# A change to a kernel

A Trainium2 kernel in Tile. Each change is traced through the code before it is run; then its result is given, and at the end why.

## The inputs

From the reference program:

~~~python
kernel_name = 'mk_recurrent_d1_jaxref_r4_34a3f0'
def setup_inputs(seed: int=0):
    np.random.seed(seed)
    _w = jnp.asarray
    def _L0_attn_setup():
        import jax, jax.numpy as jnp
        import numpy as np
        EPS = 1e-06
        def _l2_norm(t):
            inv = 1.0 / jnp.linalg.norm(t, ord=2, axis=-2)
            return t * inv[:, None, :]
        key = jax.random.key(seed)
        ks = jax.random.split(key, 8)
        B, C, D = (16, 512, 256)
        s = 1.0 / np.sqrt(D)
        return {'x': jax.random.normal(ks[0], (B, C, D), dtype=jnp.float32), 'Wq': jax.random.normal(ks[1], (D, D), dtype=jnp.float32) * s, 'bq': jnp.zeros((D,), dtype=jnp.float32), 'Wk': jax.random.normal(ks[2], (D, D), dtype=jnp.float32) * s, 'bk': jnp.zeros((D,), dtype=jnp.float32), 'Wv': jax.random.normal(ks[3], (D, D), dtype=jnp.float32) * s, 'bv': jnp.zeros((D,), dtype=jnp.float32), 'gamma': jax.random.normal(ks[4], (1,), dtype=jnp.float32) * 0.1}
    _L0_attn_in = _L0_attn_setup()
    def _L0_ffn_setup():
        import jax, jax.numpy as jnp
        import numpy as np
        BLOCK = 16
        _GRID = jnp.array([0.0, 0.5, 1.0, 1.5, 2.0, 3.0, 4.0, 6.0], dtype=jnp.float32)
        _MID = jnp.array([0.25, 0.75, 1.25, 1.75, 2.5, 3.5, 5.0], dtype=jnp.float32)
        def fp4_quant_dequant(x):
            shape = x.shape
            xb = x.reshape(shape[:-1] + (shape[-1] // BLOCK, BLOCK))
            scale = jnp.max(jnp.abs(xb), axis=-1, keepdims=True) / 6.0
            scale = jnp.maximum(scale, jnp.float32(1e-12))
            xn = xb / scale
            idx = jnp.searchsorted(_MID, jnp.abs(xn))
            q = _GRID[idx] * jnp.sign(xn) * scale
            return q.reshape(shape)
        def fp4_linear(x, w):
            xq = fp4_quant_dequant(x)
            wq = fp4_quant_dequant(w)
            return jnp.einsum('bsk,nk->bsn', xq, wq)
        key = jax.random.key(seed)
        k1, k2, k3, k4 = jax.random.split(key, 4)
        H, I = (256, 704)
        x = jax.random.normal(k1, (4, 1024, H), dtype=jnp.float32)
        w_gate = jax.random.normal(k2, (I, H), dtype=jnp.float32) * 0.02
        w_up = jax.random.normal(k3, (I, H), dtype=jnp.float32) * 0.02
        w_down = jax.random.normal(k4, (H, I), dtype=jnp.float32) * 0.02
        return {'x': x, 'w_gate': w_gate, 'w_up': w_up, 'w_down': w_down}
    _L0_ffn_in = _L0_ffn_setup()
    _d = {'L0_attn_x': _L0_attn_in['x'], 'L0_attn_Wq': _L0_attn_in['Wq'], 'L0_attn_bq': _L0_attn_in['bq'], 'L0_attn_Wk': _L0_attn_in['Wk'], 'L0_attn_bk': _L0_attn_in['bk'], 'L0_attn_Wv': _L0_attn_in['Wv'], 'L0_attn_bv': _L0_attn_in['bv'], 'L0_attn_gamma': _L0_attn_in['gamma'], 'L0_ffn_w_gate': _L0_ffn_in['w_gate'], 'L0_ffn_w_up': _L0_ffn_in['w_up'], 'L0_ffn_w_down': _L0_ffn_in['w_down']}
    _x0 = _d['L0_attn_x']
    _d['L0_attn_x'] = jax.random.normal(jax.random.fold_in(jax.random.key(seed), 1), (4, 2048, 256), dtype=_x0.dtype)
    del _x0
    return _d
~~~

## The kernel

This version passes the check below.

~~~python
from contextlib import ExitStack
import concourse.bass as bass
import concourse.tile as tile
from concourse import mybir
from concourse.masks import make_identity
from concourse._compat import with_exitstack
F32 = mybir.dt.float32
BF16 = mybir.dt.bfloat16
AF = mybir.ActivationFunctionType
ALU = mybir.AluOpType
AX = mybir.AxisListType
LN_EPS = 1e-5
ATT_EPS = 1e-6
MIN_SCALE = 1e-12
BLK = 16
MIDS = [(0.25, 1.0), (0.75, 1.0), (1.25, 1.0), (1.75, 1.0), (2.5, 2.0), (3.5, 2.0), (5.0, 4.0)]
@with_exitstack
def kernel_body(
    ctx: ExitStack,
    tc: tile.TileContext,
    x: bass.AP,
    wq: bass.AP,
    bq: bass.AP,
    wk: bass.AP,
    bk: bass.AP,
    wv: bass.AP,
    bv: bass.AP,
    gamma: bass.AP,
    w_gate: bass.AP,
    w_up: bass.AP,
    w_down: bass.AP,
    out: bass.AP,
):
    nc = tc.nc
    B, C, L = x.shape
    FF = w_gate.shape[0]
    P = 128
    T = 2
    GT = T * P
    NG = C // GT
    KC = L // P
    NB = FF // 64
    NIC = (FF + P - 1) // P
    const = ctx.enter_context(tc.tile_pool(name="const", bufs=1))
    wide = ctx.enter_context(tc.tile_pool(name="wide", bufs=2))
    small = ctx.enter_context(tc.tile_pool(name="small", bufs=3))
    roll = ctx.enter_context(tc.tile_pool(name="roll", bufs=NG + 3))
    xin = ctx.enter_context(tc.tile_pool(name="xin", bufs=2 * NG))
    ps_tp = ctx.enter_context(tc.tile_pool(name="ps_tp", bufs=2, space=bass.MemoryType.PSUM))
    ps_gu = ctx.enter_context(tc.tile_pool(name="ps_gu", bufs=2, space=bass.MemoryType.PSUM))
    ps_od = ctx.enter_context(tc.tile_pool(name="ps_od", bufs=2, space=bass.MemoryType.PSUM))
    ps_gr = ctx.enter_context(tc.tile_pool(name="ps_gr", bufs=1, space=bass.MemoryType.PSUM))
    setup_ctx = ExitStack()
    setup = setup_ctx.enter_context(tc.tile_pool(name="setup", bufs=1))
    def group_of(t: bass.AP, b: int, g: int) -> bass.AP:
        return t[b, g * GT : (g + 1) * GT, :].rearrange("(p t) d -> p t d", t=T)
    x_sb = {}
    def load_x(b: int):
        for g in range(NG):
            xt = xin.tile([P, T, L], F32, tag="x", name=f"x_{b}_{g}")
            nc.sync.dma_start(xt, group_of(x, b, g))
            x_sb[b, g] = xt
    load_x(0)
    wgu_n = setup.tile([P, NB, L], F32, tag="wgu_n", name="wgu_n")
    nc.scalar.dma_start(wgu_n[0:64], w_gate.rearrange("(j p) k -> p j k", p=64))
    nc.scalar.dma_start(wgu_n[64:128], w_up.rearrange("(j p) k -> p j k", p=64))
    wd_n = setup.tile([P, KC, FF], F32, tag="wd_n", name="wd_n")
    nc.scalar.dma_start(wd_n, w_down.rearrange("(t p) i -> p t i", p=P))
    wqk_n = setup.tile([P, 2, KC, L], F32, tag="wqk_n", name="wqk_n")
    nc.scalar.dma_start(wqk_n[:, 0], wq.rearrange("(t p) k -> p t k", p=P))
    nc.scalar.dma_start(wqk_n[:, 1], wk.rearrange("(t p) k -> p t k", p=P))
    wv_sb = const.tile([P, KC, L], F32, tag="wv", name="wv_sb")
    nc.scalar.dma_start(wv_sb, wv.rearrange("(t p) k -> p t k", p=P))
    bqk = const.tile([1, 2 * L], F32, tag="bqk", name="bqk")
    nc.scalar.dma_start(bqk[:, 0:L], bq.rearrange("(o n) -> o n", o=1))
    nc.scalar.dma_start(bqk[:, L : 2 * L], bk.rearrange("(o n) -> o n", o=1))
    bv_col = const.tile([P, KC], F32, tag="bv", name="bv_col")
    nc.scalar.dma_start(bv_col, bv.rearrange("(c p) -> p c", p=P))
    gam = const.tile([1, 1], F32, tag="gam", name="gam")
    nc.scalar.dma_start(gam, gamma.rearrange("(o n) -> o n", o=1))
    ident = const.tile([P, P], F32, tag="ident", name="ident")
    make_identity(nc, ident)
    ones = const.tile([P, P], F32, tag="ones", name="ones")
    nc.gpsimd.memset(ones, 1.0)
    count = const.tile([1, 1], F32, tag="count", name="count")
    nc.gpsimd.memset(count, float(C))
    def per_block(t: bass.AP, n: int) -> bass.AP:
        return t.unsqueeze(2).to_broadcast([P, n, BLK])
    def blocks(t: bass.AP) -> bass.AP:
        return t.rearrange("p (n k) -> p n k", k=BLK)
    def magnitudes(src: bass.AP, F: int, nm: str):
        n = F // BLK
        ab = wide.tile([P, F], F32, tag="ab", name=f"ab_{nm}")
        sg = wide.tile([P, F], BF16, tag="sg", name=f"sg_{nm}")
        shaped = ab, sg
        if len(src.shape) == 3:
            shaped = [t.rearrange("p (a d) -> p a d", d=src.shape[2]) for t in (ab, sg)]
        nc.scalar.activation(shaped[0], src, AF.Abs)
        nc.scalar.activation(shaped[1], src, AF.Sign)
        sc = small.tile([P, n], F32, tag="sc", name=f"sc_{nm}")
        nc.vector.tensor_reduce(sc, blocks(ab), AX.X, ALU.max)
        nc.vector.tensor_scalar(sc, sc, 1.0 / 6.0, MIN_SCALE, ALU.mult, ALU.max)
        half = small.tile([P, n], F32, tag="half", name=f"half_{nm}")
        nc.vector.tensor_scalar(half, sc, 0.5, None, ALU.mult)
        return ab, sg, sc, half
    def dequantized(dst: bass.AP, acc: bass.AP, sg: bass.AP, half: bass.AP, n: int):
        nc.vector.tensor_tensor(acc, acc, sg, ALU.mult)
        nc.vector.tensor_tensor(blocks(dst), blocks(acc), per_block(half, n), ALU.mult)
    def quantize(src: bass.AP, F: int, nm: str) -> bass.AP:
        n = F // BLK
        ab, sg, sc, half = magnitudes(src, F, nm)
        nc.vector.reciprocal(sc, sc)
        nc.vector.tensor_tensor(blocks(ab), blocks(ab), per_block(sc, n), ALU.mult)
        acc = wide.tile([P, F], BF16, tag="acc", name=f"acc_{nm}")
        for i, (mid, step) in enumerate(reversed(MIDS)):
            if i == 0:
                nc.vector.tensor_scalar(acc, ab, mid, step, ALU.is_gt, ALU.mult)
            elif step != 1.0:
                f = wide.tile([P, F], BF16, tag="f", name=f"f_{nm}_{i}")
                nc.vector.tensor_scalar(f, ab, mid, step, ALU.is_gt, ALU.mult)
                nc.vector.tensor_tensor(acc, acc, f, ALU.add)
            else:
                nc.vector.scalar_tensor_tensor(acc, ab, mid, acc, ALU.is_gt, ALU.add)
        dequantized(ab, acc, sg, half, n)
        return ab
    def quantize_weights(dst: bass.AP, src: bass.AP, F: int, nm: str):
        n = F // BLK
        ab, sg, sc, half = magnitudes(src, F, nm)
        acc = wide.tile([P, F], BF16, tag="acc", name=f"acc_{nm}")
        for i, (mid, step) in enumerate(MIDS):
            th = small.tile([P, n], F32, tag="th", name=f"th_{nm}_{i}")
            nc.vector.tensor_scalar(th, sc, mid, None, ALU.mult)
            f = acc if i == 0 else wide.tile([P, F], BF16, tag="f", name=f"f_{nm}_{i}")
            nc.vector.tensor_tensor(blocks(f), blocks(ab), per_block(th, n), ALU.is_gt)
            if i:
                nc.vector.scalar_tensor_tensor(acc, f, step, acc, ALU.mult, ALU.add)
        dequantized(dst, acc, sg, half, n)
    def inv_sqrt(dst: bass.AP, v: bass.AP, nm: str):
        shape = list(v.shape)
        y = small.tile(shape, F32, tag=f"isq_y{shape[0]}", name=f"isq_y_{nm}", bufs=1)
        r = small.tile(shape, F32, tag=f"isq_r{shape[0]}", name=f"isq_r_{nm}", bufs=1)
        nc.scalar.activation(y, v, AF.Sqrt)
        nc.vector.reciprocal(r, y)
        nc.vector.tensor_tensor(r, r, v, ALU.mult)
        nc.vector.tensor_tensor(y, y, r, ALU.add)
        nc.vector.tensor_scalar(y, y, 0.5, None, ALU.mult)
        nc.vector.reciprocal(dst, y)
    stats = {}
    def statistics(b: int):
        mv = small.tile([P, NG * T, 2], F32, tag="mv", name=f"mv_{b}", bufs=2)
        for g in range(NG):
            for t in range(T):
                st = small.tile([P, 6], F32, tag="bn", name=f"bn_{b}_{g}_{t}")
                nc.vector.bn_stats(st, x_sb[b, g][:, t, :])
                nc.vector.bn_aggr(mv[:, g * T + t, :], st)
        ve = small.tile([P, NG * T], F32, tag="ve", name=f"ve_{b}", bufs=2)
        nc.vector.tensor_scalar(ve, mv[:, :, 1], LN_EPS, None, ALU.add)
        rstd = small.tile([P, NG * T], F32, tag="rstd", name=f"rstd_{b}", bufs=2)
        inv_sqrt(rstd, ve, f"ln{b}")
        stats[b] = mv, rstd
    statistics(0)
    wgu = const.tile([P, KC, NB * P], F32, tag="wgu", name="wgu")
    for j0 in range(0, NB, 4):
        nb = min(4, NB - j0)
        wz = wide.tile([P, nb * L], F32, tag="h", name=f"wz_{j0}")
        quantize_weights(
            wz, wgu_n[:, j0 : j0 + nb, :].rearrange("p j k -> p (j k)"), nb * L, f"gu{j0}"
        )
        for c in range(KC):
            tp = ps_tp.tile([P, 512], F32, tag="tp", name=f"tp_gu{j0}_{c}")
            for j in range(nb):
                nc.tensor.transpose(
                    tp[:, j * P : (j + 1) * P], wz[:, j * L + c * P : j * L + (c + 1) * P], ident
                )
            nc.scalar.copy(wgu[:, c, j0 * P : (j0 + nb) * P], tp[:, : nb * P])
    wdt = const.tile([P, NIC, L], F32, tag="wdt", name="wdt")
    wdz = wide.tile([P, KC * FF], F32, tag="h", name="wdz")
    quantize_weights(wdz, wd_n.rearrange("p t i -> p (t i)"), KC * FF, "d")
    for ic in range(NIC):
        w = min(P, FF - ic * P)
        tp = ps_tp.tile([P, 512], F32, tag="tp", name=f"tp_d{ic}")
        for t in range(KC):
            nc.tensor.transpose(
                tp[:w, t * P : (t + 1) * P], wdz[:, t * FF + ic * P : t * FF + ic * P + w], ident
            )
        nc.scalar.copy(wdt[:w, ic, :], tp[:w, :L])
    wqkt = const.tile([P, KC, 2 * L], F32, tag="wqkt", name="wqkt")
    for c in range(KC):
        tp = ps_tp.tile([P, 512], F32, tag="tp", name=f"tp_qk{c}")
        for s in range(2):
            for t in range(KC):
                o = s * L + t * P
                nc.tensor.transpose(tp[:, o : o + P], wqk_n[:, s, t, c * P : (c + 1) * P], ident)
        nc.scalar.copy(wqkt[:, c, :], tp)
    setup_ctx.close()
    alg = ctx.enter_context(tc.tile_pool(name="alg", bufs=1))
    xnt, gates = {}, {}
    def group(b: int, g: int, gram):
        nm = f"{b}_{g}"
        mv, rstd = stats[b]
        xn = wide.tile([P, T, L + 1], F32, tag="xn", name=f"xn_{nm}")
        nc.gpsimd.memset(xn[:, :, L : L + 1], 1.0)
        for t in range(T):
            i = g * T + t
            nc.vector.tensor_scalar(
                xn[:, t, 0:L],
                x_sb[b, g][:, t, :],
                mv[:, i, 0:1],
                rstd[:, i : i + 1],
                ALU.subtract,
                ALU.mult,
            )
        for t in range(T):
            for c in range(KC):
                nc.tensor.matmul(
                    gram[:, c, 0 : L + 1],
                    xn[:, t, c * P : (c + 1) * P],
                    xn[:, t, :],
                    start=(g == 0 and t == 0),
                    stop=(g == NG - 1 and t == T - 1),
                )
        tp = ps_tp.tile([P, 512], F32, tag="tp", name=f"tp_xn{nm}")
        for c in range(KC):
            for t in range(T):
                o = c * GT + t * P
                nc.tensor.transpose(tp[:, o : o + P], xn[:, t, c * P : (c + 1) * P], ident)
        xt = roll.tile([P, KC, GT], F32, tag="xnt", name=f"xnt_{nm}")
        nc.scalar.copy(xt.rearrange("p c t -> p (c t)"), tp)
        xnt[b, g] = xt
        xq = quantize(xn[:, :, 0:L], T * L, f"x{nm}")
        tp = ps_tp.tile([P, 512], F32, tag="tp", name=f"tp_xq{nm}")
        for c in range(KC):
            for t in range(T):
                o = c * GT + t * P
                s = t * L + c * P
                nc.tensor.transpose(tp[:, o : o + P], xq[:, s : s + P], ident)
        xqt = wide.tile([P, KC, GT], F32, tag="xqt", name=f"xqt_{nm}")
        nc.scalar.copy(xqt.rearrange("p c t -> p (c t)"), tp)
        h = wide.tile([P, T * FF], F32, tag="h", name=f"h_{nm}")
        for t in range(T):
            for j0 in range(0, NB, 4):
                nb = min(4, NB - j0)
                gu = ps_gu.tile([P, 512], F32, tag="gu", name=f"gu_{nm}_{t}_{j0}")
                for c in range(KC):
                    nc.tensor.matmul(
                        gu[:, : nb * P],
                        xqt[:, c, t * P : (t + 1) * P],
                        wgu[:, c, j0 * P : (j0 + nb) * P],
                        start=(c == 0),
                        stop=(c == KC - 1),
                    )
                pair = gu[:, : nb * P].rearrange("p (j s f) -> p j s f", s=2, f=64)
                si = wide.tile([P, 4, 64], F32, tag="si", name=f"si_{nm}_{t}_{j0}", bufs=3)
                nc.scalar.activation(si[:, :nb, :], pair[:, :, 0, :], AF.Silu)
                o = t * FF + j0 * 64
                nc.vector.tensor_tensor(
                    h[:, o : o + nb * 64].rearrange("p (j f) -> p j f", f=64),
                    si[:, :nb, :],
                    pair[:, :, 1, :],
                    ALU.mult,
                )
        hq = quantize(h, T * FF, f"h{nm}")
        hqt = wide.tile([P, NIC, GT], F32, tag="hqt", name=f"hqt_{nm}")
        for i0 in range(0, NIC, 2):
            tp = ps_tp.tile([P, 512], F32, tag="tp", name=f"tp_h{nm}_{i0}")
            rows = [min(P, FF - ic * P) for ic in range(i0, min(i0 + 2, NIC))]
            for i, w in enumerate(rows):
                for t in range(T):
                    o = i * GT + t * P
                    s = t * FF + (i0 + i) * P
                    nc.tensor.transpose(tp[:w, o : o + P], hq[:, s : s + w], ident)
            if len(set(rows)) == 1:
                nc.scalar.copy(
                    hqt[: rows[0], i0 : i0 + len(rows), :].rearrange("p c t -> p (c t)"),
                    tp[: rows[0], : len(rows) * GT],
                )
            else:
                for i, w in enumerate(rows):
                    nc.scalar.copy(hqt[:w, i0 + i, :], tp[:w, i * GT : (i + 1) * GT])
        od = ps_od.tile([P, T, L], F32, tag="od", name=f"dn_{nm}")
        for t in range(T):
            for ic in range(NIC):
                w = min(P, FF - ic * P)
                nc.tensor.matmul(
                    od[:, t, :],
                    hqt[:w, ic, t * P : (t + 1) * P],
                    wdt[:w, ic, :],
                    start=(ic == 0),
                    stop=(ic == NIC - 1),
                )
        gate = roll.tile([P, T, L], F32, tag="gate", name=f"gate_{nm}")
        nc.scalar.activation(gate, od, AF.Silu)
        gates[b, g] = gate
    def attention(b: int, gram):
        row = slice(0, 1)
        S = alg.tile([P, KC, L + 1], F32, tag="S", name=f"S_{b}")
        nc.scalar.copy(S, gram[:, :, 0 : L + 1])
        ps = ps_od.tile([P, 512], F32, tag="od", name=f"pu_{b}")
        for c in range(KC):
            nc.tensor.matmul(
                ps[row, c * P : (c + 1) * P], S[:, c, L : L + 1], ident, start=True, stop=True
            )
        u_row = alg.tile([1, L], F32, tag="u", name=f"u_{b}")
        nc.vector.tensor_copy(u_row, ps[row, 0:L])
        R = alg.tile([P, KC, 2 * L], F32, tag="R", name=f"R_{b}")
        for c in range(KC):
            ps = ps_od.tile([P, 512], F32, tag="od", name=f"pr_{b}_{c}")
            for k in range(KC):
                nc.tensor.matmul(
                    ps, S[:, k, c * P : (c + 1) * P], wqkt[:, k, :], start=(k == 0), stop=False
                )
            nc.tensor.matmul(ps, u_row[:, c * P : (c + 1) * P], bqk, start=False, stop=True)
            nc.scalar.copy(R[:, c, :], ps)
        ps = ps_od.tile([P, 512], F32, tag="od", name=f"prr_{b}")
        for k in range(KC):
            nc.tensor.matmul(
                ps[row, :], S[:, k, L : L + 1], wqkt[:, k, :], start=(k == 0), stop=False
            )
        nc.tensor.matmul(ps[row, :], count, bqk, start=False, stop=True)
        r_row = alg.tile([1, 2 * L], F32, tag="rr", name=f"rr_{b}")
        nc.vector.tensor_copy(r_row, ps[row, :])
        pr = alg.tile([P, KC, 2 * L], F32, tag="pr", name=f"prod_{b}")
        nc.vector.tensor_tensor(pr, wqkt, R, ALU.mult)
        pr_row = alg.tile([1, 2 * L], F32, tag="prr", name=f"prodr_{b}")
        nc.vector.tensor_tensor(pr_row, bqk, r_row, ALU.mult)
        ps = ps_od.tile([P, 512], F32, tag="od", name=f"pn_{b}")
        for k in range(KC):
            nc.tensor.matmul(ps[row, :], ones[:, 0:1], pr[:, k, :], start=(k == 0), stop=False)
        nc.tensor.matmul(ps[row, :], ones[row, 0:1], pr_row, start=False, stop=True)
        n2 = alg.tile([1, 2 * L], F32, tag="n2", name=f"n2_{b}")
        nc.vector.tensor_copy(n2, ps[row, :])
        inv = alg.tile([1, 2 * L], F32, tag="inv", name=f"inv_{b}")
        inv_sqrt(inv, n2, f"n{b}")
        ps = ps_od.tile([P, KC, L], F32, tag="od", name=f"pa_{b}")
        for c in range(KC):
            j = slice(L + c * P, L + (c + 1) * P)
            for k in range(KC):
                nc.tensor.matmul(
                    ps[:, c, :], wqkt[:, k, j], R[:, k, 0:L], start=(k == 0), stop=False
                )
            nc.tensor.matmul(ps[:, c, :], bqk[:, j], r_row[:, 0:L], start=False, stop=True)
        G = alg.tile([P, KC, L], F32, tag="G", name=f"G_{b}")
        nc.scalar.copy(G, ps)
        ps = ps_od.tile([P, KC, L], F32, tag="od", name=f"pi_{b}")
        for c in range(KC):
            j = slice(L + c * P, L + (c + 1) * P)
            nc.tensor.matmul(ps[:, c, :], inv[:, j], inv[:, 0:L], start=True, stop=True)
        nc.vector.tensor_tensor(G, G, ps, ALU.mult)
        G1 = alg.tile([P, KC, L], F32, tag="G1", name=f"G1_{b}")
        nc.vector.tensor_scalar(G1, G, 1.0, None, ALU.add)
        ps = ps_od.tile([P, 512], F32, tag="od", name=f"pg_{b}")
        for k in range(KC):
            nc.tensor.matmul(
                ps[row, 0:L], ones[:, 0:1], G[:, k, :], start=(k == 0), stop=(k == KC - 1)
            )
        tg = alg.tile([1, L], F32, tag="tg", name=f"tg_{b}")
        nc.vector.scalar_tensor_tensor(
            tg, r_row[:, 0:L], ATT_EPS, inv[:, 0:L], ALU.mult, ALU.mult
        )
        nc.vector.tensor_tensor(tg, tg, ps[row, 0:L], ALU.add)
        nc.vector.tensor_scalar(tg, tg, float(L), None, ALU.add)
        nc.vector.reciprocal(tg, tg)
        nc.vector.tensor_scalar(tg, tg, gam, None, ALU.mult)
        ps = ps_od.tile([P, 512], F32, tag="od", name=f"pt_{b}")
        nc.tensor.matmul(ps[:, 0:L], ones[row, :], tg, start=True, stop=True)
        tgb = alg.tile([P, L], F32, tag="tgb", name=f"tgb_{b}")
        nc.vector.tensor_copy(tgb, ps[:, 0:L])
        ps = ps_od.tile([P, KC, L], F32, tag="od", name=f"pm_{b}")
        for c in range(KC):
            for k in range(KC):
                nc.tensor.matmul(
                    ps[:, c, :],
                    wv_sb[:, k, c * P : (c + 1) * P],
                    G1[:, k, :],
                    start=(k == 0),
                    stop=(k == KC - 1),
                )
        M = alg.tile([P, KC, L], F32, tag="M", name=f"M_{b}", bufs=2)
        for c in range(KC):
            nc.vector.tensor_tensor(M[:, c, :], tgb, ps[:, c, :], ALU.mult)
            d = M[:, c, c * P : (c + 1) * P]
            nc.vector.tensor_tensor(d, d, ident, ALU.add)
        ps = ps_od.tile([P, 512], F32, tag="od", name=f"pc_{b}")
        for k in range(KC):
            nc.tensor.matmul(
                ps[row, 0:L],
                bv_col[:, k : k + 1],
                G1[:, k, :],
                start=(k == 0),
                stop=(k == KC - 1),
            )
        m_row = alg.tile([1, L], F32, tag="mr", name=f"mr_{b}", bufs=2)
        nc.vector.tensor_tensor(m_row, tg, ps[row, 0:L], ALU.mult)
        return M, m_row
    def finish(b: int, g: int, M, m_row):
        od = ps_od.tile([P, T, L], F32, tag="od", name=f"at_{b}_{g}")
        xt, gate = xnt.pop((b, g)), gates.pop((b, g))
        for t in range(T):
            for c in range(KC):
                nc.tensor.matmul(
                    od[:, t, :],
                    xt[:, c, t * P : (t + 1) * P],
                    M[:, c, :],
                    start=(c == 0),
                    stop=False,
                )
            nc.tensor.matmul(od[:, t, :], ones[0:1, :], m_row, start=False, stop=True)
        nc.vector.tensor_tensor(gate, gate, od, ALU.mult)
        nc.gpsimd.tensor_tensor(gate, gate, x_sb.pop((b, g)), ALU.add)
        nc.sync.dma_start(group_of(out, b, g), gate)
    last = None
    for b in range(B):
        gram = ps_gr.tile([P, KC, 512], F32, tag="gram", name=f"gram_{b}")
        for g in range(NG):
            group(b, g, gram)
            if last is not None:
                finish(b - 1, g, *last)
            if b + 1 < B and g == NG // 4:
                load_x(b + 1)
            if b + 1 < B and g == NG // 2:
                statistics(b + 1)
        last = attention(b, gram)
    for g in range(NG):
        finish(B - 1, g, *last)
_INS = [
    'L0_attn_x',
    'L0_attn_Wq',
    'L0_attn_bq',
    'L0_attn_Wk',
    'L0_attn_bk',
    'L0_attn_Wv',
    'L0_attn_bv',
    'L0_attn_gamma',
    'L0_ffn_w_gate',
    'L0_ffn_w_up',
    'L0_ffn_w_down',
]
_OUTS = [((4, 2048, 256), 'float32')]
def kernel(**inputs):
    import numpy as _np
    import concourse.bacc as _bacc
    import concourse.tile as _tile
    from concourse import mybir as _mybir
    from concourse.bass_utils import run_bass_kernel_spmd as _run
    nc = _bacc.Bacc("TRN2", target_bir_lowering=False, num_devices=1)
    arrays, args = {}, []
    for name in _INS:
        a = _np.ascontiguousarray(inputs[name])
        arrays[f"in_{name}_dram"] = a
        args.append(nc.dram_tensor(f"in_{name}_dram", a.shape, _mybir.dt.from_np(a.dtype), kind="ExternalInput").ap())
    for i, (shape, dtype) in enumerate(_OUTS):
        dt = _mybir.dt.from_np(_np.dtype(dtype))
        args.append(nc.dram_tensor(f"out_{i}_dram", shape, dt, kind="ExternalOutput").ap())
    with _tile.TileContext(nc) as tc:
        kernel_body(tc, *args)
    r = _run(nc, [arrays], core_ids=[0])
    got = tuple(r.results[0][f"out_{i}_dram"] for i in range(len(_OUTS)))
    return got[0]
~~~

## The check

Each version is built for the chip and then run in the instruction-level simulator with its race detector on. The run must end, and the outputs must be finite and agree with the reference within bounds. A version can fail by a data race, a semaphore race, a deadlock, NaN or inf, wrong values, a read of memory that it has not written, or a refusal by the build. The simulator fills memory that was never written with NaN and refuses most reads of bytes that still belong to an earlier tile. Tile gives a tile its slot at its first write; tiles of one tag take their slots in the order in which the code first writes them, while other ready work may be reordered; a deadlock over slots is found when the kernel is built. The race detector takes semaphore waits and drains, with what follows from them, as order. Queue order serves between TensorE's matmuls and transposes, except in the row-tile case below; on another engine it does not order a compute instruction's write after an earlier compute instruction's read, whatever the distance. It also counts as data races, when nothing orders them, two engines on one PSUM bank and 32-partition quadrant, reads included; two matmuls from different row tiles of one tiling mode into one bank and quadrant; and two Pool instructions in which different Q7 cores both read or both write the same 16 partitions, the cores being counted from each operand's start partition. A wait on an engine's compute instruction covers its earlier compute instructions. Most reads of SBUF or PSUM bytes last written under another tensor's name are refused, padding included.

## Change 1, to the kernel above

~~~diff
--- before.py
+++ after.py
@@ -195,7 +195,7 @@
     setup_ctx.close()
     alg = ctx.enter_context(tc.tile_pool(name="alg", bufs=1))
     xnt, gates = {}, {}
-    def group(b: int, g: int, gram):
+    def front(b: int, g: int, gram):
         nm = f"{b}_{g}"
         mv, rstd = stats[b]
         xn = wide.tile([P, T, L + 1], F32, tag="xn", name=f"xn_{nm}")
@@ -252,13 +252,18 @@
                 pair = gu[:, : nb * P].rearrange("p (j s f) -> p j s f", s=2, f=64)
                 si = wide.tile([P, 4, 64], F32, tag="si", name=f"si_{nm}_{t}_{j0}", bufs=3)
                 nc.scalar.activation(si[:, :nb, :], pair[:, :, 0, :], AF.Silu)
+                up = wide.tile([P, 4, 64], F32, tag="up", name=f"up_{nm}_{t}_{j0}", bufs=3)
+                nc.scalar.copy(up[:, :nb, :], pair[:, :, 1, :])
                 o = t * FF + j0 * 64
-                nc.vector.tensor_tensor(
-                    h[:, o : o + nb * 64].rearrange("p (j f) -> p j f", f=64),
-                    si[:, :nb, :],
-                    pair[:, :, 1, :],
+                nc.gpsimd.tensor_tensor(
+                    h[:, o : o + nb * 64],
+                    si[:, :nb, :].rearrange("p j f -> p (j f)"),
+                    up[:, :nb, :].rearrange("p j f -> p (j f)"),
                     ALU.mult,
                 )
+        return h
+    def back(b: int, g: int, h):
+        nm = f"{b}_{g}"
         hq = quantize(h, T * FF, f"h{nm}")
         hqt = wide.tile([P, NIC, GT], F32, tag="hqt", name=f"hqt_{nm}")
         for i0 in range(0, NIC, 2):
@@ -408,20 +413,28 @@
         nc.vector.tensor_tensor(gate, gate, od, ALU.mult)
         nc.gpsimd.tensor_tensor(gate, gate, x_sb.pop((b, g)), ALU.add)
         nc.sync.dma_start(group_of(out, b, g), gate)
-    last = None
-    for b in range(B):
-        gram = ps_gr.tile([P, KC, 512], F32, tag="gram", name=f"gram_{b}")
-        for g in range(NG):
-            group(b, g, gram)
-            if last is not None:
-                finish(b - 1, g, *last)
-            if b + 1 < B and g == NG // 4:
-                load_x(b + 1)
-            if b + 1 < B and g == NG // 2:
-                statistics(b + 1)
-        last = attention(b, gram)
+    order = [(b, g) for b in range(B) for g in range(NG)]
+    grams, whole = {}, {}
+    def start(b: int, g: int):
+        if g == 0:
+            grams[b] = ps_gr.tile([P, KC, 512], F32, tag="gram", name=f"gram_{b}")
+        h = front(b, g, grams[b])
+        if g == NG - 1:
+            whole[b] = attention(b, grams[b])
+        return h
+    h = start(0, 0)
+    for i, (b, g) in enumerate(order):
+        ahead = start(*order[i + 1]) if i + 1 < len(order) else None
+        back(b, g, h)
+        h = ahead
+        if b > 0:
+            finish(b - 1, g, *whole[b - 1])
+        if b + 1 < B and g == NG // 4:
+            load_x(b + 1)
+        if b + 1 < B and g == NG // 2:
+            statistics(b + 1)
     for g in range(NG):
-        finish(B - 1, g, *last)
+        finish(B - 1, g, *whole[B - 1])
 _INS = [
     'L0_attn_x',
     'L0_attn_Wq',
~~~

### Trace

1. The hunks. Constants: B=4, C=2048, L=256, FF=704, T=2, GT=256, NG=8, KC=2, NB=11, NIC=6.
- Hunk 1 renames `group` to `front`.
- Hunk 2 adds tag `up` ([128,4,64] fp32, bufs=3, pool `wide`) with a ScalarE copy out of PSUM tile `gu`. It moves the multiply into `h` from VectorE to GpSimd, with 2-D views. The function is split at `return h`, and the rest becomes `back`.
- Hunk 3 rewrites the driver. `start` of item i+1 is traced before `back` of item i, and `attention(b)` follows `front(b, 7)`. It touches the lifetimes of tags `h`, `xnt`, `gate`, `x`, `gram`, `M`, `mr`, `mv`, `rstd`, `ab`, `od` and `tp`.

2. Are the new operands legal? GpSimd reads `si` and `up` and writes `h`, all fp32 in SBUF. The Trainium skill, "PSUM — Partial Sum Buffer", bars GpSimd from PSUM, and `nc.scalar.copy(up[:, :nb, :], pair[:, :, 1, :])` takes the PSUM read instead. For j0 = 0, 4, 8, nb = 4, 4, 3. `si[:, :3, :]` flattens to 192 contiguous columns, matching `h[:, o : o + 192]`. The ScalarE copy writes the slice `up[:, :nb]` that is then read. Across t, o = 0, 256, 512, 704, 960, 1216, ending at 1408 = T*FF, so `h` is fully written. Both readers of the `gu` bank are now on ScalarE, so no second reading engine meets that bank.

3. Neighbours on Pool: `memset(xn[:, :, L : L + 1])`, the new multiplies, and the `gate` add in `finish`. Every operand starts at partition 0 with 128 partitions, so each Q7 core keeps its own 16 partitions in all of them. No explicit wait is removed, because the kernel has none and Tile derives them from tile accesses.

4. Does the space fit? Per partition, in KiB:
- const: about 33.5 (`wgu` 11, `wdt` 6, `wqkt` 4, `wv` 2, `bqk` 2 and small tiles give about 26.5; 33.5 was an overcount and 26.5 is used).
- wide: `ab` 11, `sg` 5.5, `acc` 5.5, `f` 5.5, `h` 11, `xn` about 4.1, `xqt` 4, `hqt` 12, `si` 3, `up` 3, total about 65.
- roll: 22 + 22. xin: 32. small: about 9.
- setup: 11 + 5.5 + 4 = 20.5. alg: about 34.

The sum with both setup and alg counted is about 231, and with alg replacing setup about 210. That is near the ≈208 in the Trainium skill, "SBUF — State Buffer", so it is added up in bytes.
- const: wv 2048, bqk 2048, bv 32, gam 32, ident 512, ones 512, count 32, wgu 11264, wdt 6144, wqkt 4096, total 26720.
- wide: 11264 + 5632×3 + 11264 + 2×2080 + 4096 + 12288 + 3072 + 3072 = 66112.
- roll 45056, xin 32768.
- small: sc, half and th 3×3×352 = 3168; mv 256; bn 96; ve 128; rstd 128; isq 64×2 + 2048×2 = 4224; total 8000.
- alg: S 2080, u 1024, R 4096, rr 2048, pr 4096, prr 2048, n2 2048, inv 2048, G 2048, G1 2048, tg 1024, tgb 1024, M 4096, mr 2048, total 31776.

The total is 210432 bytes against 208 KiB = 212992. It fits by 2560 bytes, with 32-byte padding per partition. PSUM is unchanged at 2+2+2+2 banks.

5. Trace order of the driver:
- Prologue: front(0,0).
- i=0: front(0,1), back(0,0).
- i=2: load_x(1). i=4: statistics(1).
- i=6: front(0,7), attention(0), back(0,6).
- i=7: gram_1, front(1,0), back(0,7).
- i=8: front(1,1), back(1,0), finish(0,0).
- i=31: `ahead` is None, back(3,7), finish(2,7), then finish(3,0..7).

`stats[1]` exists from i=4, before its use at i=7. `whole[0]` exists from i=6. `gates[0,0]` exists from i=0, and `gates[3,7]` from i=31, before the tail loop.

6. Tag `h`, 2 slots. At i=0, h(0,0) and h(0,1) are live. At i=1, h(0,2) needs the slot of h(0,0), whose last readers are the Abs and Sign activations in back(0,0), traced earlier. Two slots suffice.

7. Tag `ab`, 2 slots. The write order is x00, x01, h00, x02, h01, and so on. Each tile's last readers, the transposes in the same function, precede the write two places later. `acc`, `sg`, `f`, `tp`, `od`, `xn`, `xqt` and `hqt` are likewise consumed inside the function that writes them.

8. Tag `xnt`, NG+3 = 11 slots. Before finish(0,0) at i=8, the written tiles are (0,0..7), (1,0) and (1,1), which is 10. finish(0,0) frees one, and at i=9 front(1,2) brings the count back to 10. At i=15, front(2,0) meets (0,7) and (1,0..7): 1+8+1 = 10. The peak of 10 is below 11. Tag `gate` peaks at 8+1 = 9.

9. Tag `x`, 16 slots. Batches 0 and 1 fill all 16 at i=2. load_x(2) is traced at i=10, after finish(0,0..2). x(2,0..2) take those slots, and x(2,3..7) must wait for finish(0,3..7), traced at i=11..15. Do those finishes depend on batch 2?
- finish(0,g) needs `xnt`, `gates`, `whole[0]`, and an `od` slot in write order behind dn(1,g).
- back(1,g) needs only batch 1 data.
- statistics(2) at i=12 reads x(2,5..7), freed at i=13..15. It takes tags `bn`, `mv`, `ve`, `rstd` and `isq_*128`, none of which `front`, `back` or `finish` allocates.

Ready work may be reordered past the blocked loads and statistics, so this much has no cycle.

10. What is new at i=15? front(2,0) needs `stats[2]`, so x(2,7), so finish(0,7), which frees x(0,7) through `nc.gpsimd.tensor_tensor(gate, gate, x_sb.pop((b, g)), ALU.add)`. finish(0,7) is traced after front(2,0) and back(1,7).
- finish(0,7) writes `od` tile at_0_7. The `od` write order is dn(1,7), then at_0_7, so at_0_7 follows dn(1,7).
- dn(1,7) reads `hqt`, which comes from `quantize(h, ...)` in back(1,7), whose `ab` tile is ab_h1_7.
- The `ab` write order is ab_x2_0, in front(2,0), then ab_h1_7.
- ab_x2_0 is the Abs of xn(2,0), which reads `mv` and `rstd` of batch 2. `rstd` comes from `ve` over `mv[:, :, 1]`, all 16 columns, so it needs x(2,7).

The chain closes: x(2,7) waits on finish(0,7), which waits on dn(1,7), then ab_h1_7, ab_x2_0, rstd_2, and x(2,7) again. No seventeenth slot exists: at that point x(0,7), x(1,0..7) and x(2,0..6) hold all 16, and batch 1's tiles are freed only from i=16. Tags `tp` and `sg` carry the same order. In the old loop group(2,0) followed finish(0,7), so this edge did not exist.

11. The same boundary at i=7 is harmless, since x(1,*) had free slots.

12. Remaining places:
- gram_1 (bufs=1) waits only for the `S` copy in attention(0), traced at i=6.
- `M` and `mr` have 2 slots. M_1 is written at i=14 beside M_0, and M_2 at i=22 after finish(0,7) has released M_0.
- `mv` has 2 slots: mv_2 follows mv_0, last read at i=6.
- The arithmetic is unchanged.

13. Weighing. The operands, coverage and slot counts close, and SBUF fits by about 2.5 KiB, a possible refusal only if padding is coarser than counted. The cycle of step 10 follows from slot counts and per-tag write order, so it holds on every schedule. It should be found when the kernel is built. The forecast is a deadlock at the step from batch 1 to batch 2.

Verdict before the run: it deadlocks (chance of passing: 6 in 100).

### Result

The version deadlocked.

~~~text
DeadlockException: Deadlock detected!
Tile xn_2_2_3613 (needed by I-3614, InstMemset from kernel.py::202) is waiting for a slot of tag 'xn' of pool 'wide' (bufs=2); all of that tag's slots are held by xn_2_0_3281, xn_2_1_3447.
Tile x_2_7_2468 (needed by I-2469, InstDMACopy from kernel.py::61) is waiting for a slot of tag 'x' of pool 'xin' (bufs=16); all of that tag's slots are held by x_0_7_99, x_1_0_1013, x_1_1_1015, x_1_2_1017, x_1_3_1019, x_1_4_1021, x_1_5_1023, x_1_6_1025, x_1_7_1027, x_2_0_2454, x_2_1_2456, x_2_2_2458, x_2_3_2460, x_2_4_2462, x_2_5_2464, x_2_6_2466.
If the tiles on a line above must be live at the same time, raise bufs= for their tag or give some of them another tag.
  line 467, in kernel: with _tile.TileContext(nc) as tc:
~~~

## Trying a fix

Step 10 found this. The message's `x_2_7` is the eighth load of batch 2, and the sixteen holders named are that step's `x_0_7`, `x_1_0..7` and `x_2_0..6`. The `xn_2_2` line, held by `xn_2_0` and `xn_2_1`, is its backlog. finish(0,7) must precede front(2,0).

~~~diff
--- before.py
+++ after.py
@@ -425,9 +425,9 @@
     h = start(0, 0)
     for i, (b, g) in enumerate(order):
+        if b > 0:
+            finish(b - 1, g, *whole[b - 1])
         ahead = start(*order[i + 1]) if i + 1 < len(order) else None
         back(b, g, h)
         h = ahead
-        if b > 0:
-            finish(b - 1, g, *whole[b - 1])
         if b + 1 < B and g == NG // 4:
             load_x(b + 1)
~~~

At i=15, at_0_7 now precedes dn(1,7) in `od` order and follows only batch 1 work, so x(0,7) is freed without batch 2; i=23 closes alike. finish(0,0) at i=8 finds `whole[0]` from i=6 and `gates[0,0]` from i=0. The `xnt` peak falls to 9 and `gate` to 8. No bytes are added. The 2560-byte SBUF margin and races that the deadlock hid remain the risk. Chance of passing: 88 in 100.

The patched version passed the check.

The pass confirms the repair: no deadlock, no hidden race, and room in SBUF, though not the 2560-byte margin. The patched version was not run on a chip. "finish(0,7) must precede front(2,0)" is too strong. `front` writes no `od` tile, so preceding `back(1, 7)` would already break step 10's chain. In `od` order at_0_7 follows work of batches 0 and 1, not of batch 1 alone; none of it needs batch 2. The patch cures the fault for the check. It keeps the whole change, and i=23 is mended by the same move.

## Why change 1 failed

The rule is the check's: a tile takes a slot at its first write, and tiles of one tag are first written in code order. The release of a slot that a tile waits for must therefore not depend, through data, slots or the write order of any tag, on work that needs the waiting tile.

The kernel before change 1 was protected by its driver: `finish(b - 1, g, *last)` stood before the next batch's `group`, although `load_x(b + 1)` was already traced at `g == NG // 4`.

On a chip. The build stops while the instructions are being ordered, so no program exists and nothing reaches a chip.

The trace in hindsight. The forecast was right, and step 10 decided it. The message does not name that step's middle links, through `ab` and `od`; they rest on the code.

Step 4's rough figures are off: "alg: about 34" is 31.0, "small: about 9" is 7.8, the 26.5 used for const is 26.1, "about 231" is 226.0 and "about 210" is 205.5. Its byte sum of 210432 recounts correctly. Its limit of 212992 rested on the approximate figure in the Trainium skill, "SBUF — State Buffer".

The space doubt of step 13 was not a second fault: the patched version keeps tag `up` and builds. It also keeps the ScalarE copy and GpSimd multiply of steps 2 and 3, which the simulator accepts.

To carry over. When a driver is changed to trace the next item's first half ahead of the current item's second half, recount each full tag at the batch boundary. Check that the call freeing the slot a prefetch load waits for does not depend, through data, slots or any tag's write order, on work that needs that load.
